# A change to a kernel

A Trainium2 kernel in raw Bass for eight cores. Each change is traced through the code before it is run; then its result is given, and at the end why.

## The inputs

From the reference program:

~~~python
kernel_name = 'mk_prb_d1_jaxref_2048_a9c745'
~~~

The reference program's inputs, by name, type and shape, before any split over the cores:

~~~text
L0_attn_x: float32 [2, 8192, 2048]
L0_attn_Wq: float32 [2048, 2048]
L0_attn_bq: float32 [2048]
L0_attn_Wk: float32 [2048, 512]
L0_attn_bk: float32 [512]
L0_attn_Wv: float32 [2048, 512]
L0_attn_bv: float32 [512]
L0_attn_Wo: float32 [2048, 2048]
L0_attn_bo: float32 [2048]
L0_ffn_wq_gate: int32 [5632, 2048]
L0_ffn_s_gate: float32 [5632]
L0_ffn_wq_up: int32 [5632, 2048]
L0_ffn_s_up: float32 [5632]
L0_ffn_wq_down: int32 [2048, 5632]
L0_ffn_s_down: float32 [2048]
~~~

## The kernel

This version passes the check below. Parts that the changes do not touch are left out, as marked.

~~~python
import contextlib
import math
import numpy as np
import concourse.bass as bass
import concourse.mybir as mybir
from concourse.bass_utils import run_bass_kernel_spmd
F32 = mybir.dt.float32
BF16 = mybir.dt.bfloat16
I32 = mybir.dt.int32
U8 = mybir.dt.uint8
AF = mybir.ActivationFunctionType
ALU = mybir.AluOpType
AX = mybir.AxisListType
T = 8192
D = 2048
OWN = 2048
HID = 5632
NCH = 16
NHT = 44
EXPS = 1.0 / math.sqrt(128.0)
LN_EPS = 1e-5
# ... lines 22 to 42 stand in the diff
    qsin_in = nc.dram_tensor("qsin", [128, OWN], F32, kind="ExternalInput").ap()
# ... lines 44 to 54 stand in the diff
        return nc.alloc_sbuf_tensor_at(name, shape, dt, offset=off).ap()
    BASE = 16896
    A0, B0_, C0, F0 = BASE, BASE + 94208, BASE + 126976, BASE + 159744
    FP = F0
    def fp_(name, shape, dt, nbytes):
        nonlocal FP
        ap = at(name, FP, shape, dt)
        FP += (nbytes + 31) & ~31
        return ap
    masks = fp_("masks_s", [128, 512], F32, 2048)
    bvb = fp_("bvb", [128, 512], F32, 2048)
    bqs = fp_("bqs", [128, 16], F32, 64)
    bks = fp_("bks", [128, 4], F32, 16)
    sgs = fp_("sgs", [128, 44], F32, 176)
    sus = fp_("sus", [128, 44], F32, 176)
    eps_c = fp_("eps_c", [128, 1], F32, 4)
    cb_c = fp_("cb_c", [1, 1], F32, 4)
    mk2 = fp_("mk2", [1, 4], F32, 16)
# ... lines 73 to 89 stand in the diff
    s3c = [fp_(f"s3c{i}", [128, 1], F32, 4) for i in range(2)]
    s4c = [fp_(f"s4c{i}", [128, 1], F32, 4) for i in range(2)]
    mcell = [fp_(f"mcell{i}", [128, 1], F32, 4) for i in range(2)]
    vcell = [fp_(f"vcell{i}", [128, 1], F32, 4) for i in range(2)]
    tcell = [fp_(f"tcell{i}", [128, 1], F32, 4) for i in range(2)]
    rcell = [fp_(f"rcell{i}", [128, 1], F32, 4) for i in range(2)]
    FP = (FP + 63) & ~63
    FL = FP
    assert FL - F0 <= 13312, FL - F0
# ... lines 99 to 109 left out
    wkv_f = at("wkv_f", FL + 16384, [128, 1024], F32)
    rp_a = at("rp_a", FL + 20480, [128, 512], F32)
    rp_b = at("rp_b", FL + 22528, [128, 512], F32)
    rp_c = at("rp_c", FL + 24576, [128, 512], F32)
    tbl = [at(f"tbl{i}", FL + 26624 + 4096 * i, [128, 1024], F32) for i in range(2)]
    sqst = at("sqst", FL + 34816, [128, 1024], F32)
    guT = at("guT", A0, [128, 44 * 1024], BF16)
    gu3 = guT.rearrange("p (a c) -> p a c", a=44)
    xnf = at("xnf", B0_, [128, 16 * 1024], BF16)
# ... lines 119 to 134 stand in the diff
    fstg = [at(f"fstg{i}", A0 + 69888 + 2048 * i, [128, 1024], BF16) for i in range(2)]
    attb = at("attb", A0 + 73984, [128, 8 * 128], BF16)
    sqa = at("sqa", A0 + 76032, [128, 512], BF16)
    xnq = at("xnq", A0 + 77056, [128, 16 * 512], BF16)
    xnq3 = xnq.rearrange("p (a c) -> p a c", a=16)
    qt = at("qt", B0_, [128, 8 * OWN], BF16)
    wqb8 = at("wqb8", C0, [128, 16 * 1024], BF16)
    wqb83 = wqb8.rearrange("p (a c) -> p a c", a=16)
    featT2 = at("featT2", C0, [128, 8 * OWN], BF16)
    f23 = featT2.rearrange("p (a c) -> p a c", a=8)
    ra_a = at("ra_a", FL, [128, 512], F32)
    ra_b = at("ra_b", FL + 2048, [128, 512], F32)
    ra_c = at("ra_c", FL + 4096, [128, 512], F32)
    qrope = at("qrope", FL + 6144, [128, 2 * OWN], F32)
# ... lines 149 to 163 stand in the diff
    AVF = [P[:, o:o + 129] for o in AVOFF]
    with contextlib.ExitStack() as stack:
        def sem(name):
            return stack.enter_context(nc.semaphore(name))
        s_const = sem("const_ld")
# ... lines 169 to 194 left out
        s_km = sem("k_norm_max")
        s_kmax = sem("k_running_max")
# ... lines 197 to 208 stand in the diff
        s_gc = sem("g_cast")
        s_uc = sem("u_cast")
        s_dc = sem("d_cast")
# ... lines 212 to 221 stand in the diff
        s_vh = sem("vh_ld")
# ... lines 223 to 245 left out
        s_att = sem("att_scaled")
# ... lines 247 to 253 stand in the diff
        s_xy_ld = [sem("xy_ld0"), sem("xy_ld1")]
        s_o = sem("o_mm")
# ... lines 256 to 263 stand in the diff
            S_BASE.append(S_BASE[-1] + 16 * qch_ + 16)
        def wait_kv_stage(e):
# ... lines 266 to 270 left out
            e.wait_ge(s_v_st[1], 512)
# ... lines 272 to 280 stand in the diff
                e.wait_ge(s_f_st[0], 256)
# ... lines 282 to 288 stand in the diff
            e.dma_start(out=sel_f[:], in_=sel_in[:, :]).then_inc(s_const, 16)
            e.dma_start(out=masks[:], in_=masks_in[:, :]).then_inc(s_const, 16)
            e.dma_start(out=bqs[:], in_=bq_t[:, :]).then_inc(s_const, 16)
            e.dma_start(out=bks[:], in_=bk_t[:, :]).then_inc(s_const, 16)
# ... lines 293 to 298 stand in the diff
                e.dma_start(out=wkv_f[:, 0:512], in_=wk3[dt]).then_inc(s_wkv_ld, 16)
                e.dma_start(out=wkv_f[:, 512:1024], in_=wv3[dt]).then_inc(s_wkv_ld, 16)
            for r in range(NCH):
# ... lines 302 to 308 left out
                for j in range(4 * r, 4 * r + 4):
                    if j >= 2:
                        e.wait_ge(s_xn, j - 1)
                        e.wait_ge(s_sq, 4 * (j - 1))
# ... lines 313 to 319 stand in the diff
                e.dma_start(out=xnf3[:, :, :],
                            in_=xo_pv[:, :, F * 1024:(F + 1) * 1024]).then_inc(s_xnf, 16)
                for ht in range(NHT):
                    n, pp = F * NHT + ht, ht % 2
                    if n >= 2:
                        e.wait_ge(s_gc, n - 1)
                    e.dma_start(out=wg8[pp][:], in_=wg_d[:, ht]).then_inc(s_g_ld[pp], 16)
# ... lines 327 to 337 stand in the diff
                else:
                    wait_attn(e, 0)
                for gl in range(2):
                    e.dma_start(out=kth[:, gl * T:(gl + 1) * T],
                                in_=kt_scr[2 * H + gl][:, :]).then_inc(s_kv, 16)
                if H == 0:
                    e.dma_start(out=qrope[:, 0:OWN], in_=qcos_in[:, :]).then_inc(s_kv, 16)
                    e.dma_start(out=qrope[:, OWN:2 * OWN], in_=qsin_in[:, :]).then_inc(s_kv, 16)
                for dt in range(16):
                    if dt >= 2:
                        e.wait_ge(s_wqc, 16 * H + dt - 1)
                    e.dma_start(out=wqf[:, (dt % 2) * 1024:(dt % 2) * 1024 + 1024],
                                in_=wq[dt * 128:(dt + 1) * 128, H * 1024:(H + 1) * 1024]
                                ).then_inc(s_wq_ld[dt % 2], 16)
                for qch in range(4):
                    if qch:
                        e.wait_ge(s_q, 32 * H + 8 * qch)
# ... lines 355 to 383 stand in the diff
                e.wait_ge(s_selev, 4 * (r + 1))
# ... lines 385 to 390 left out
                e.wait_ge(s_vev, 4 * (r + 1))
# ... lines 392 to 403 stand in the diff
                    wait_ffn(e)
# ... lines 405 to 416 left out
                                        ).then_inc(s_f_st[pr % 2], 16)
# ... lines 418 to 439 stand in the diff
            e.memset(vst[0][:], 0.0)
# ... lines 441 to 450 left out
            for r in range(NCH):
                rb = r % 2
                for jj in range(4):
# ... lines 454 to 467 left out
                    e.tensor_tensor(out=s3c[ib][:], in0=s3c[ib][:], in1=s4c[ib][:],
                                    op=ALU.add).then_inc(s_ln1, 1)
                    e.wait_ge(s_ln1, j + 1)
                    e.tensor_tensor(out=s2c[ib][:], in0=s2c[ib][:], in1=s3c[ib][:], op=ALU.add)
                    e.tensor_tensor(out=tcell[ib][:], in0=mcell[ib][:], in1=s1c[ib][:],
                                    op=ALU.mult).then_inc(s_ln2, 1)
                    e.wait_ge(s_ln2, j + 1)
                    e.tensor_tensor(out=vcell[ib][:], in0=s2c[ib][:], in1=tcell[ib][:],
                                    op=ALU.subtract).then_inc(s_var, 1)
# ... lines 477 to 479 left out
                    e.tensor_scalar(out=xnb[ib][:], in0=xb[ib][:], scalar1=mcell[ib][:],
                                    scalar2=rcell[ib][:], op0=ALU.subtract,
                                    op1=ALU.mult).then_inc(s_xn, 1)
# ... lines 483 to 496 left out
                for g in range(4):
# ... lines 498 to 501 left out
                    e.tensor_scalar(out=rp_a[:], in0=BK[2 + g % 2], scalar1=bks[:, g:g + 1],
                                    scalar2=None, op0=ALU.add).then_inc(s_kb, 1)
# ... lines 504 to 510 left out
                    e.tensor_tensor(out=rp_b[:], in0=rp_b[:], in1=tbl[rb][:, 512:1024],
                                    op=ALU.mult).then_inc(s_kr1, 1)
                    e.wait_ge(s_kr1, i + 1)
                    e.tensor_tensor(out=ktst[g % 2][:], in0=rp_c[:], in1=rp_b[:],
                                    op=ALU.add).then_inc(s_kt, 1)
                    e.wait_ge(s_kt, i + 1)
                    e.tensor_tensor(out=sqk[:], in0=ktst[g % 2][:], in1=ktst[g % 2][:],
                                    op=ALU.mult).then_inc(s_sqk, 1)
                    e.wait_ge(s_kn, i + 1)
                    e.reduce_max(out=tn[0:1, 0:1], in_=ROW, axis=AX.X).then_inc(s_km, 1)
# ... lines 521 to 523 left out
                for t4 in range(4):
# ... lines 525 to 527 left out
                    for g in range(4):
                        o = g * 516 + t4 * 129
                        vev = e.tensor_tensor(out=vst[rb][:, o:o + 128],
                                              in0=BK[4 + t4 % 2][:, g * 128:(g + 1) * 128],
# ... lines 532 to 584 stand in the diff
                else:
# ... lines 586 to 591 left out
                for qch in range(4):
                    for hl in range(8):
# ... lines 594 to 598 left out
                        e.tensor_scalar(out=ra_a[:], in0=BK[hl % 2], scalar1=bqs[:, h:h + 1],
                                        scalar2=None, op0=ALU.add).then_inc(s_qb, 1)
# ... lines 601 to 605 left out
                        e.tensor_tensor(out=ra_b[:], in0=ra_b[:],
                                        in1=qrope[:, OWN + qch * 512: OWN + (qch + 1) * 512],
                                        op=ALU.mult).then_inc(s_qr1, 1)
                        e.wait_ge(s_qr1, i + 1)
                        qs = qt[:, hl * OWN + qch * 512: hl * OWN + (qch + 1) * 512]
                        e.tensor_tensor(out=qs, in0=ra_c[:], in1=ra_b[:],
                                        op=ALU.add).then_inc(s_qk, 1)
                        e.wait_ge(s_qk, i + 1)
                        e.tensor_tensor(out=sqa[:], in0=qs, in1=qs,
                                        op=ALU.mult).then_inc(s_sqq, 1)
# ... lines 616 to 618 left out
                        if hl % 2 == 1:
# ... lines 620 to 625 left out
                            e.tensor_tensor(out=tn[0:1, 2:3], in0=tn[0:1, 2:3],
                                            in1=mk2[0:1, kg:kg + 1],
                                            op=ALU.mult).then_inc(s_c2, 1)
# ... lines 629 to 633 left out
                            e.tensor_copy(out=ccol[:, ci:ci + 1],
                                          in_=P[:, 3584:3585]).then_inc(s_cc, 1)
                for u in range(16 * H, 16 * H + 16):
# ... lines 637 to 661 left out
                    for hh in range(2):
                        hl = 2 * pr + hh
                        e.wait_ge(s_ft, 2 * u + hh + 1)
                        if H == 0:
                            if hh == 0 and u >= 2:
                                e.wait_ge(s_f_st[pr % 2], 32 * (u // 2))
                            e.tensor_copy(out=fstg[pr % 2][:, hh * 512:(hh + 1) * 512],
                                          in_=P[:, 3584:4096]).then_inc(s_fev, 1)
                        else:
# ... lines 671 to 698 stand in the diff
                    ib = j % 2
# ... lines 700 to 708 left out
                    e.activation(out=rcell[ib][:], in_=vcell[ib][:], func=AF.Ln, bias=eps_c[:],
                                 scale=1.0 / D).then_inc(s_lnv, 1)
                    e.wait_ge(s_lnv, j + 1)
                    e.activation(out=rcell[ib][:], in_=rcell[ib][:], func=AF.Exp,
                                 scale=-0.5).then_inc(s_rstd, 1)
                for i in range(4 * r, 4 * r + 4):
                    e.wait_ge(s_kb, i + 1)
                    e.copy(out=rp_b[0:64, :], in_=rp_a[64:128, :])
                    e.copy(out=rp_b[64:128, :], in_=rp_a[0:64, :]).then_inc(s_krot, 1)
            wait_kv_stage(e)
            for F in range(2):
# ... lines 720 to 738 stand in the diff
                else:
                    wait_attn(e, 0)
                for i in range(32 * H, 32 * H + 32):
                    e.wait_ge(s_qb, i + 1)
                    e.copy(out=ra_b[0:64, :], in_=ra_a[64:128, :])
                    e.copy(out=ra_b[64:128, :], in_=ra_a[0:64, :]).then_inc(s_qrot, 1)
# ... lines 745 to 777 left out
        def tensor_program(e):
            for r in range(NCH):
# ... lines 780 to 813 left out
                for t4 in range(4):
                    if 4 * r + t4 >= 2:
                        e.wait_ge(s_vev, 4 * r + t4 - 1)
                    for dt in range(16):
                        vmm = e.matmul(out=BK[4 + t4 % 2],
# ... lines 819 to 821 left out
                    vmm.then_inc(s_v, 1)
# ... lines 823 to 877 stand in the diff
                    wait_ffn(e)
# ... lines 879 to 923 left out
                for u in range(16 * H, 16 * H + 16):
# ... lines 925 to 947 left out
                    for hh in range(2):
# ... lines 949 to 951 left out
                        for k in range(4):
                            sl = hh * 4 + k
                            ftm = e.matmul(out=P[:, 3584 + k * 128: 3584 + (k + 1) * 128],
                                           lhsT=attb[:, sl * 128:(sl + 1) * 128],
# ... lines 956 to 975 stand in the diff
        blk.gpsimd(gpsimd_program)
# ... lines 977 to 981 left out
def _rope_tables(positions):
# ... lines 983 to 986 left out
    kcos = np.ascontiguousarray(np.concatenate([cos, cos], axis=0).astype(np.float32))
    ksin = np.ascontiguousarray(np.concatenate([-sin, sin], axis=0).astype(np.float32))
    return kcos, ksin
def host_inmaps(L0_attn_x, L0_attn_Wq, L0_attn_bq, L0_attn_Wk, L0_attn_bk,
# ... lines 991 to 994 left out
    wq = np.ascontiguousarray(np.asarray(L0_attn_Wq, dtype=np.float32))
    wk = np.ascontiguousarray(np.asarray(L0_attn_Wk, dtype=np.float32))
    wv = np.ascontiguousarray(np.asarray(L0_attn_Wv, dtype=np.float32))
    wo = np.ascontiguousarray(np.asarray(L0_attn_Wo, dtype=np.float32))
# ... lines 999 to 1001 left out
    bo = np.asarray(L0_attn_bo, dtype=np.float32)
    wg = np.asarray(L0_ffn_wq_gate, dtype=np.int32)
    wu = np.asarray(L0_ffn_wq_up, dtype=np.int32)
    wd = np.asarray(L0_ffn_wq_down, dtype=np.int32)
    sg = np.asarray(L0_ffn_s_gate, dtype=np.float32)
    su = np.asarray(L0_ffn_s_up, dtype=np.float32)
    sd = np.asarray(L0_ffn_s_down, dtype=np.float32)
    wgH = np.ascontiguousarray(
        wg.astype(np.uint8).reshape(44, 128, 16, 128).transpose(3, 0, 2, 1))
# ... lines 1011 to 1024 stand in the diff
    for cid in range(8):
        b, c = cid // 4, cid % 4
        qcos, qsin = _rope_tables(4 * np.arange(OWN) + c)
# ... lines 1028 to 1030 left out
        for dblk in range(4):
            mask[:, dblk * 128:(dblk + 1) * 128] = np.where(
                128 * dblk + kp <= 4 * jq + c, 0.0, -1e9).astype(np.float32)
        sel = np.zeros((128, 32), dtype=np.float32)
# ... lines 1035 to 1044 stand in the diff
def kernel(**inputs):
    in_maps = host_inmaps(**inputs)
    nc = build_program()
    res = run_bass_kernel_spmd(nc, in_maps, core_ids=list(range(8)))
# ... lines 1049 to 1055 stand in the diff
    print("built ok")
~~~

## The check

Each version is built for the chip and then run in the instruction-level simulator with its race detector on. The run must end, and the outputs must be finite and agree with the reference within bounds. A version can fail by a data race, a semaphore race, a deadlock, NaN or inf, wrong values, a read of memory that it has not written, or a refusal by the build. The simulator fills memory that was never written with NaN and refuses most reads of bytes that still belong to an earlier tile.

## Change 1, to the kernel above

~~~diff
--- before.py
+++ after.py
@@ -22,21 +22,21 @@
 def build_program():
     nc = bass.Bass("TRN2", target_bir_lowering=False)
     x_in = nc.dram_tensor("x_full", [T, D], F32, kind="ExternalInput").ap()
-    x_own = nc.dram_tensor("x_own", [OWN, D], F32, kind="ExternalInput").ap()
+    x_ownT = nc.dram_tensor("x_ownT", [16, 128, OWN], F32, kind="ExternalInput").ap()
     wq = nc.dram_tensor("wq", [D, 2048], F32, kind="ExternalInput").ap()
     wk = nc.dram_tensor("wk", [D, 512], F32, kind="ExternalInput").ap()
     wv = nc.dram_tensor("wv", [D, 512], F32, kind="ExternalInput").ap()
-    wo = nc.dram_tensor("wo", [D, D], F32, kind="ExternalInput").ap()
+    wo = nc.dram_tensor("wo_t", [128, 16, 16, 128], F32, kind="ExternalInput").ap()
     bq_t = nc.dram_tensor("bq_t", [128, 16], F32, kind="ExternalInput").ap()
     bk_t = nc.dram_tensor("bk_t", [128, 4], F32, kind="ExternalInput").ap()
     bv_bc = nc.dram_tensor("bv_bc", [128, 512], F32, kind="ExternalInput").ap()
-    bo_bc = nc.dram_tensor("bo_bc", [128, 2048], F32, kind="ExternalInput").ap()
+    bo_t = nc.dram_tensor("bo_t", [128, 16], F32, kind="ExternalInput").ap()
     wg_d = nc.dram_tensor("wg8", [128, 44, 16, 128], U8, kind="ExternalInput").ap()
     wu_d = nc.dram_tensor("wu8", [128, 44, 16, 128], U8, kind="ExternalInput").ap()
-    wd_d = nc.dram_tensor("wd8", [128, 8, 11, 4, 256], U8, kind="ExternalInput").ap()
+    wd_d = nc.dram_tensor("wd8", [128, 16, 44, 128], U8, kind="ExternalInput").ap()
     sg_t = nc.dram_tensor("sg_t", [128, 44], F32, kind="ExternalInput").ap()
     su_t = nc.dram_tensor("su_t", [128, 44], F32, kind="ExternalInput").ap()
-    sd_bc = nc.dram_tensor("sd_bc", [128, 2048], F32, kind="ExternalInput").ap()
+    sd_t = nc.dram_tensor("sd_t", [128, 16], F32, kind="ExternalInput").ap()
     kcos_in = nc.dram_tensor("kcos", [128, T], F32, kind="ExternalInput").ap()
     ksin_in = nc.dram_tensor("ksin", [128, T], F32, kind="ExternalInput").ap()
     qcos_in = nc.dram_tensor("qcos", [128, OWN], F32, kind="ExternalInput").ap()
@@ -44,11 +44,11 @@
     masks_in = nc.dram_tensor("masks", [128, 512], F32, kind="ExternalInput").ap()
     ident_in = nc.dram_tensor("ident", [128, 128], F32, kind="ExternalInput").ap()
     sel_in = nc.dram_tensor("sel", [128, 32], F32, kind="ExternalInput").ap()
-    out = nc.dram_tensor("out", [OWN, D], F32, kind="ExternalOutput").ap()
+    out = nc.dram_tensor("out", [16, 128, OWN], F32, kind="ExternalOutput").ap()
     kt_scr = nc.dram_tensor("kt_scr", [4, 128, T], BF16, kind="Internal").ap()
     v_scr = nc.dram_tensor("v_scr", [4, 128, 64 * 129], BF16, kind="Internal").ap()
     xo_scr = nc.dram_tensor("xo_scr", [16, 128, OWN], BF16, kind="Internal").ap()
-    ff_scr = nc.dram_tensor("ff_scr", [16, 128, D], F32, kind="Internal").ap()
+    ff_scr = nc.dram_tensor("ff_scr", [16, 128, OWN], F32, kind="Internal").ap()
     ft_scr = nc.dram_tensor("ft_scr", [8, 128, OWN], BF16, kind="Internal").ap()
     xo_pv = xo_scr.rearrange("a p c -> p a c")
     def at(name, off, shape, dt):
@@ -73,17 +73,14 @@
     tn = fp_("tn", [1, 8], F32, 32)
     tnb = fp_("tnb", [1, 2], BF16, 4)
     ccol = fp_("ccol", [128, 16], F32, 64)
-    gu128 = fp_("gu128", [128, 8], F32, 32)
     ident_f = fp_("ident_f", [128, 128], F32, 512)
     ident_bf = fp_("ident_bf", [128, 128], BF16, 256)
     sel_f = fp_("sel_f", [128, 32], F32, 128)
     sel_bf = fp_("sel_bf", [128, 32], BF16, 64)
     ones_bf = fp_("ones_bf", [128, 1], BF16, 4)
     negr_bf = fp_("negr_bf", [1, 128], BF16, 256)
-    p128r_bf = fp_("p128r_bf", [1, 128], BF16, 256)
-    m128n = fp_("m128n", [1, 128], BF16, 256)
-    xrow = fp_("xrow", [1, 1024], F32, 4096)
-    xrow_bf = fp_("xrow_bf", [1, 1024], BF16, 2048)
+    sds = fp_("sds", [128, 16], F32, 64)
+    bos = fp_("bos", [128, 16], F32, 64)
     rinv = fp_("rinv", [128, 8], F32, 32)
     s1c = [fp_(f"s1c{i}", [128, 1], F32, 4) for i in range(2)]
     s2c = [fp_(f"s2c{i}", [128, 1], F32, 4) for i in range(2)]
@@ -119,16 +116,12 @@
     xnf3 = xnf.rearrange("p (a c) -> p a c", a=16)
     wgbx = [at(f"wgbx{i}", C0 + 4096 * i, [128, 2048], BF16) for i in range(2)]
     wubx = [at(f"wubx{i}", C0 + 8192 + 4096 * i, [128, 2048], BF16) for i in range(2)]
-    wdbx = at("wdbx", C0 + 16384, [128, 2 * 4 * 264], BF16)
-    wdbx4 = wdbx.rearrange("p (s a c) -> p s a c", s=2, a=4)
-    wg8 = [at(f"wg8_{i}", C0 + 20608 + 2048 * i, [128, 2048], U8) for i in range(2)]
-    wu8 = [at(f"wu8_{i}", C0 + 24704 + 2048 * i, [128, 2048], U8) for i in range(2)]
-    wd8s = [at(f"wd8_{i}", C0 + 28800 + 1024 * i, [128, 1024], U8) for i in range(2)]
-    wd8v = [w.rearrange("p (a c) -> p a c", a=4) for w in wd8s]
-    fgo = [at(f"fgo{i}", FL + 4096 + 2048 * i, [128, 512], F32) for i in range(4)]
-    dst = [at(f"dst{i}", FL + 16384 + 1024 * i, [128, 256], F32) for i in range(2)]
-    sdb = at("sdb", FL + 18432, [128, 2048], F32)
-    dcol = at("dcol", FL + 26624, [128, 8], F32)
+    wg8 = [at(f"wg8_{i}", C0 + 16384 + 2048 * i, [128, 2048], U8) for i in range(2)]
+    wu8 = [at(f"wu8_{i}", C0 + 20480 + 2048 * i, [128, 2048], U8) for i in range(2)]
+    fgo = [at(f"fgo{i}", C0 + 24576 + 2048 * i, [128, 512], F32) for i in range(4)]
+    wd8s = [at(f"wd8_{i}", FL + 5632 * i, [128, 44 * 128], U8) for i in range(2)]
+    wdb = [at(f"wdb{i}", FL + 11264 + 11264 * i, [128, 44 * 128], BF16) for i in range(2)]
+    dst = [at(f"dst{i}", FL + 33792 + 2048 * i, [128, 512], F32) for i in range(2)]
     kth = at("kth", A0, [128, 2 * T], BF16)
     vh = at("vh", A0 + 32768, [128, 2 * 64 * 129], BF16)
     ptb = [at(f"ptb{i}", A0 + 65792 + 2048 * i, [128, 1024], BF16) for i in range(2)]
@@ -149,15 +142,12 @@
     wqf = at("wqf", FL + 22528, [128, 2048], F32)
     featT1 = at("featT1", A0, [128, 8 * OWN], BF16)
     f13 = featT1.rearrange("p (a c) -> p a c", a=8)
-    wobp = [at(f"wob{i}", A0 + 32768 + 16384 * i, [128, 16 * 512], BF16)
-            for i in range(2)]
-    wob3p = [w.rearrange("p (a c) -> p a c", a=16) for w in wobp]
-    wof = [at("wof0", FL, [128, 512], F32),
-           at("wof1", FL + 22528, [128, 512], F32)]
-    xo4 = [at(f"xo4_{i}", FL + 2048 + 2048 * i, [128, 512], F32) for i in range(2)]
-    yf4 = [at(f"yf4_{i}", FL + 6144 + 2048 * i, [128, 512], F32) for i in range(2)]
-    ost = [at(f"ost{i}", FL + 10240 + 2048 * i, [128, 512], F32) for i in range(2)]
-    bob = at("bob", FL + 14336, [128, 2048], F32)
+    W4 = A0 + 32768
+    wof = [at(f"wof{i}", W4 + 8192 * i, [128, 2048], F32) for i in range(2)]
+    wob = [at(f"wob{i}", W4 + 16384 + 4096 * i, [128, 2048], BF16) for i in range(2)]
+    xo4 = [at(f"xo4_{i}", W4 + 24576 + 8192 * i, [128, 2048], F32) for i in range(2)]
+    yf4 = [at(f"yf4_{i}", W4 + 40960 + 8192 * i, [128, 2048], F32) for i in range(2)]
+    ost = [at(f"ost{i}", W4 + 57344 + 8192 * i, [128, 2048], F32) for i in range(2)]
     P = nc.alloc_psum_tensor("P", [128, 4096], F32).ap()
     BK = [P[:, 512 * i: 512 * (i + 1)] for i in range(8)]
     AVOFF = [2048, 2177, 2306, 2560, 2689, 2818, 3072, 3201]
@@ -197,12 +187,7 @@
         s_v = sem("v_mm")
         s_vev = sem("v_evicted")
         s_v_st = [sem("v_st0"), sem("v_st1")]
-        s_sd = sem("sd_ld")
-        s_wdm = sem("wd_ones")
         s_xnf = sem("xnf_ld")
-        s_xr = sem("xrow_mm")
-        s_xrow = sem("xrow_evicted")
-        s_xrb = sem("xrow_bf")
         s_g_ld = [sem("g_ld0"), sem("g_ld1")]
         s_u_ld = [sem("u_ld0"), sem("u_ld1")]
         s_d_ld = [sem("d_ld0"), sem("d_ld1")]
@@ -212,10 +197,8 @@
         s_g = sem("g_mm")
         s_u = sem("u_mm")
         s_gs = sem("g_silu")
-        s_us = sem("u_scaled")
         s_gu = sem("gu")
         s_dm = sem("d_mm")
-        s_dcol = sem("d_col")
         s_dev = sem("d_evicted")
         s_d_st = [sem("d_st0"), sem("d_st1")]
         s_kv = sem("kth_ld")
@@ -247,7 +230,7 @@
         s_ft = sem("att_transposed")
         s_fev = sem("att_evicted")
         s_f_st = [sem("f_st0"), sem("f_st1")]
-        s_p4a = sem("bo_and_even_feat_ld")
+        s_p4a = sem("even_feat_ld")
         s_p4b = sem("odd_feat_ld")
         s_wo_ld = [sem("wo_ld0"), sem("wo_ld1")]
         s_woc = sem("wo_cast")
@@ -256,8 +239,6 @@
         s_oa = sem("xy_added")
         s_oe = sem("o_evicted")
         s_o_st = [sem("out_st0"), sem("out_st1")]
-        def d_mm_count(q, htg, tt):
-            return 18 * q + (htg + 1 if htg < 10 else 10 + tt + 1)
         UNITS = [(H, qch, pr) for H in range(2) for qch in range(4) for pr in range(4)]
         S_BASE = [0]
         for (_, qch_, _) in UNITS:
@@ -272,9 +253,9 @@
             e.wait_ge(s_kmax, 64)
             e.wait_ge(s_vev, 64)
         def wait_ffn(e):
-            e.wait_ge(s_dev, 128)
-            e.wait_ge(s_d_st[0], 1024)
-            e.wait_ge(s_d_st[1], 1024)
+            e.wait_ge(s_dev, 64)
+            e.wait_ge(s_d_st[0], 512)
+            e.wait_ge(s_d_st[1], 512)
         def wait_attn(e, H):
             e.wait_ge(s_fev, 32 * (H + 1))
             if H == 0:
@@ -282,7 +263,6 @@
                 e.wait_ge(s_f_st[1], 256)
         wk3 = wk.rearrange("(a p) f -> a p f", p=128)
         wv3 = wv.rearrange("(a p) f -> a p f", p=128)
-        DT = [P[:, 512 * b: 512 * b + 257] for b in range(8)]
         ROW = P[0:1, 3584:4096]
         def sync_program(e):
             e.dma_start(out=ident_f[:], in_=ident_in[:, :]).then_inc(s_const, 16)
@@ -293,6 +273,8 @@
             e.dma_start(out=sgs[:], in_=sg_t[:, :]).then_inc(s_const, 16)
             e.dma_start(out=sus[:], in_=su_t[:, :]).then_inc(s_const, 16)
             e.dma_start(out=bvb[:], in_=bv_bc[:, :]).then_inc(s_const, 16)
+            e.dma_start(out=sds[:], in_=sd_t[:, :]).then_inc(s_const, 16)
+            e.dma_start(out=bos[:], in_=bo_t[:, :]).then_inc(s_const, 16)
             for dt in range(16):
                 if dt:
                     e.wait_ge(s_wkv, dt)
@@ -313,7 +295,6 @@
                     e.dma_start(out=xb[j % 2][:],
                                 in_=x_in[j * 128:(j + 1) * 128, :]).then_inc(s_x_ld[j % 2], 16)
             wait_kv_stage(e)
-            e.dma_start(out=sdb[:], in_=sd_bc[:, :]).then_inc(s_sd, 16)
             for F in range(2):
                 if F > 0:
                     e.wait_ge(s_u, 88 * F)
@@ -327,11 +308,10 @@
                     if n >= 2:
                         e.wait_ge(s_uc, n - 1)
                     e.dma_start(out=wu8[pp][:], in_=wu_d[:, ht]).then_inc(s_u_ld[pp], 16)
-                for m in range(88 * F, 88 * F + 88):
+                for m in range(16 * F, 16 * F + 16):
                     if m >= 2:
                         e.wait_ge(s_dc, m - 1)
-                    e.dma_start(out=wd8s[m % 2][:],
-                                in_=wd_d[:, (m % 88) // 11, m % 11]).then_inc(s_d_ld[m % 2], 16)
+                    e.dma_start(out=wd8s[m % 2][:], in_=wd_d[:, m % 16]).then_inc(s_d_ld[m % 2], 16)
             for H in range(2):
                 if H == 0:
                     wait_ffn(e)
@@ -355,29 +335,18 @@
                     e.dma_start(out=xnq3[:, :, :],
                                 in_=xo_pv[:, :, qch * 512:(qch + 1) * 512]).then_inc(s_xnq, 16)
             wait_attn(e, 1)
-            e.dma_start(out=bob[:], in_=bo_bc[:, :]).then_inc(s_p4a, 16)
             for ft in range(0, 8, 2):
                 e.dma_start(out=f13[:, ft, :], in_=ft_scr[ft][:, :]).then_inc(s_p4a, 16)
-            for dc in range(4):
-                for ft in range(16):
-                    w = 16 * dc + ft
-                    if w >= 2:
-                        e.wait_ge(s_woc, w - 1)
-                    e.dma_start(out=wof[ft % 2][:, :],
-                                in_=wo[ft * 128:(ft + 1) * 128, dc * 512:(dc + 1) * 512]
-                                ).then_inc(s_wo_ld[ft % 2], 16)
-                for tt in range(16):
-                    o = 16 * dc + tt
-                    if o >= 2:
-                        e.wait_ge(s_oe, o - 1)
-                    e.dma_start(out=xo4[tt % 2][:],
-                                in_=x_own[tt * 128:(tt + 1) * 128, dc * 512:(dc + 1) * 512]
-                                ).then_inc(s_xy_ld[tt % 2], 16)
-                    e.dma_start(out=yf4[tt % 2][:],
-                                in_=ff_scr[tt][:, dc * 512:(dc + 1) * 512]
-                                ).then_inc(s_xy_ld[tt % 2], 16)
-            e.wait_ge(s_o_st[0], 512)
-            e.wait_ge(s_o_st[1], 512)
+            for o in range(16):
+                if o >= 2:
+                    e.wait_ge(s_woc, o - 1)
+                e.dma_start(out=wof[o % 2][:], in_=wo[:, o]).then_inc(s_wo_ld[o % 2], 16)
+                if o >= 2:
+                    e.wait_ge(s_oe, 4 * (o - 1))
+                e.dma_start(out=xo4[o % 2][:], in_=x_ownT[o]).then_inc(s_xy_ld[o % 2], 16)
+                e.dma_start(out=yf4[o % 2][:], in_=ff_scr[o]).then_inc(s_xy_ld[o % 2], 16)
+            e.wait_ge(s_o_st[0], 128)
+            e.wait_ge(s_o_st[1], 128)
         def gpsimd_program(e):
             for r in range(NCH):
                 rb = r % 2
@@ -392,12 +361,12 @@
                 for g in range(4):
                     e.dma_start(out=v_scr[g][:, r * 516:(r + 1) * 516],
                                 in_=vst[rb][:, g * 516:(g + 1) * 516]).then_inc(s_v_st[rb], 16)
-            for q in range(16):
-                F, dc = q // 8, q % 8
-                for tt in range(8):
-                    e.wait_ge(s_dev, 8 * q + tt + 1)
-                    e.dma_start(out=ff_scr[F * 8 + tt][:, dc * 256:(dc + 1) * 256],
-                                in_=dst[tt % 2][:]).then_inc(s_d_st[tt % 2], 16)
+            for m in range(32):
+                F, o = m // 16, m % 16
+                for tc in range(2):
+                    e.wait_ge(s_dev, 2 * m + tc + 1)
+                    e.dma_start(out=ff_scr[o][:, F * 1024 + tc * 512:F * 1024 + (tc + 1) * 512],
+                                in_=dst[tc][:]).then_inc(s_d_st[tc], 16)
             for H in range(2):
                 if H == 0:
                     wait_kv_stage(e)
@@ -418,22 +387,17 @@
             wait_attn(e, 1)
             for ft in range(1, 8, 2):
                 e.dma_start(out=f13[:, ft, :], in_=ft_scr[ft][:, :]).then_inc(s_p4b, 16)
-            for dc in range(4):
-                for tt in range(16):
-                    o = 16 * dc + tt
-                    e.wait_ge(s_oe, o + 1)
-                    e.dma_start(out=out[tt * 128:(tt + 1) * 128, dc * 512:(dc + 1) * 512],
-                                in_=ost[tt % 2][:]).then_inc(s_o_st[tt % 2], 16)
-            e.wait_ge(s_o_st[0], 512)
-            e.wait_ge(s_o_st[1], 512)
+            for o in range(16):
+                e.wait_ge(s_oe, 4 * (o + 1))
+                e.dma_start(out=out[o], in_=ost[o % 2][:]).then_inc(s_o_st[o % 2], 16)
+            e.wait_ge(s_o_st[0], 128)
+            e.wait_ge(s_o_st[1], 128)
         def vector_program(e):
-            e.wait_ge(s_const, 128)
+            e.wait_ge(s_const, 160)
             e.tensor_copy(out=ident_bf[:], in_=ident_f[:])
             e.tensor_copy(out=sel_bf[:], in_=sel_f[:])
             e.memset(ones_bf[:], 1.0)
             e.memset(negr_bf[:], -1.0)
-            e.memset(p128r_bf[:], 128.0)
-            e.memset(m128n[:], -128.0)
             e.memset(eps_c[:], LN_EPS)
             e.memset(cb_c[:], -0.5 * math.log(128.0))
             e.memset(mk2[:], 0.0)
@@ -532,53 +496,42 @@
                                               in1=bvb[:, g * 128:(g + 1) * 128], op=ALU.add)
                     vev.then_inc(s_vev, 1)
             wait_kv_stage(e)
-            e.memset(wdbx[:], 128.0).then_inc(s_wdm, 1)
-            def evict_down(q):
-                dc = q % 8
-                for tt in range(8):
-                    uses = 4 * q + tt // 2
-                    if uses:
-                        e.wait_ge(s_d_st[tt % 2], 16 * uses)
-                    e.wait_ge(s_dcol, 8 * q + tt + 1)
-                    e.scalar_tensor_tensor(out=dst[tt % 2][:], in0=DT[tt][:, 0:256],
-                                           scalar=dcol[:, tt:tt + 1],
-                                           in1=sdb[:, dc * 256:(dc + 1) * 256],
-                                           op0=ALU.subtract, op1=ALU.mult).then_inc(s_dev, 1)
+            def cast_gate_up(n):
+                pp = n % 2
+                e.wait_ge(s_g_ld[pp], 16 * (n // 2 + 1))
+                if n >= 2:
+                    e.wait_ge(s_u, 2 * (n - 1))
+                e.tensor_scalar(out=wgbx[pp][:], in0=wg8[pp][:], scalar1=-128.0, scalar2=None,
+                                op0=ALU.add).then_inc(s_gc, 1)
+                e.wait_ge(s_u_ld[pp], 16 * (n // 2 + 1))
+                e.tensor_scalar(out=wubx[pp][:], in0=wu8[pp][:], scalar1=-128.0, scalar2=None,
+                                op0=ALU.add).then_inc(s_uc, 1)
+            def cast_down(m):
+                e.wait_ge(s_d_ld[m % 2], 16 * (m // 2 + 1))
+                if m >= 2:
+                    e.wait_ge(s_dm, 2 * (m - 1))
+                e.tensor_scalar(out=wdb[m % 2][:], in0=wd8s[m % 2][:], scalar1=-128.0,
+                                scalar2=None, op0=ALU.add).then_inc(s_dc, 1)
+            cast_gate_up(0)
             for F in range(2):
-                for tc in range(2):
-                    e.wait_ge(s_xr, 2 * F + tc + 1)
-                    e.tensor_copy(out=xrow[0:1, tc * 512:(tc + 1) * 512],
-                                  in_=ROW).then_inc(s_xrow, 1)
-                e.wait_ge(s_xrow, 2 * (F + 1))
-                e.tensor_copy(out=xrow_bf[:], in_=xrow[:]).then_inc(s_xrb, 1)
                 for ht in range(NHT):
-                    n, pp = F * NHT + ht, ht % 2
-                    e.wait_ge(s_g_ld[pp], 16 * (n // 2 + 1))
-                    if n >= 2:
-                        e.wait_ge(s_u, 2 * (n - 1))
-                    e.tensor_copy(out=wgbx[pp][:], in_=wg8[pp][:]).then_inc(s_gc, 1)
-                    e.wait_ge(s_u_ld[pp], 16 * (n // 2 + 1))
-                    e.tensor_copy(out=wubx[pp][:], in_=wu8[pp][:]).then_inc(s_uc, 1)
+                    n = F * NHT + ht
+                    if ht + 1 < NHT:
+                        cast_gate_up(n + 1)
+                    else:
+                        cast_down(16 * F)
                     for tc in range(2):
-                        e.wait_ge(s_us, 2 * n + tc + 1)
-                        e.tensor_tensor(out=gu3[:, ht, tc * 512:(tc + 1) * 512],
-                                        in0=fgo[2 * tc][:], in1=fgo[2 * tc + 1][:],
-                                        op=ALU.mult).then_inc(s_gu, 1)
+                        e.wait_ge(s_gs, 2 * n + tc + 1)
+                        e.wait_ge(s_u, 2 * n + tc + 1)
+                        e.scalar_tensor_tensor(out=gu3[:, ht, tc * 512:(tc + 1) * 512],
+                                               in0=BK[4 * (n % 2) + 2 + tc],
+                                               scalar=sus[:, ht:ht + 1],
+                                               in1=fgo[2 * (n % 2) + tc][:],
+                                               op0=ALU.mult, op1=ALU.mult).then_inc(s_gu, 1)
+                for m in range(16 * F + 1, 16 * F + 16):
+                    cast_down(m)
                 if F == 0:
-                    e.wait_ge(s_sd, 16)
-                    e.wait_ge(s_wdm, 1)
-                for dc in range(8):
-                    q = 8 * F + dc
-                    for htg in range(11):
-                        m = 11 * q + htg
-                        e.wait_ge(s_d_ld[m % 2], 16 * (m // 2 + 1))
-                        if m >= 2:
-                            e.wait_ge(s_dm, d_mm_count((m - 2) // 11, (m - 2) % 11, 7))
-                        e.tensor_copy(out=wdbx4[:, m % 2, :, 0:256],
-                                      in_=wd8v[m % 2][:, :, :]).then_inc(s_dc, 1)
-                        if htg == 0 and dc > 0:
-                            evict_down(q - 1)
-                evict_down(8 * F + 7)
+                    cast_gate_up(NHT)
             for H in range(2):
                 if H == 0:
                     wait_ffn(e)
@@ -671,28 +624,27 @@
                             e.tensor_copy(out=f23[:, hl, qch * 512:(qch + 1) * 512],
                                           in_=P[:, 3584:4096]).then_inc(s_fev, 1)
             wait_attn(e, 1)
-            for dc in range(4):
-                for ft in range(16):
-                    w = 16 * dc + ft
-                    e.wait_ge(s_wo_ld[ft % 2], 16 * (w // 2 + 1))
-                    if ft == 0 and dc >= 2:
-                        e.wait_ge(s_o, 16 * (dc - 1))
-                    e.tensor_copy(out=wob3p[dc % 2][:, ft, :],
-                                  in_=wof[ft % 2][:]).then_inc(s_woc, 1)
-                for tt in range(16):
-                    o = 16 * dc + tt
-                    e.wait_ge(s_o, o + 1)
-                    e.wait_ge(s_p4a, 80)
-                    e.wait_ge(s_xy_ld[tt % 2], 32 * (o // 2 + 1))
-                    if o >= 2:
-                        e.wait_ge(s_o_st[tt % 2], 16 * (o // 2))
-                    e.tensor_tensor(out=ost[tt % 2][:], in0=BK[tt % 2],
-                                    in1=bob[:, dc * 512:(dc + 1) * 512], op=ALU.add)
-                    e.tensor_tensor(out=xo4[tt % 2][:], in0=xo4[tt % 2][:], in1=yf4[tt % 2][:],
-                                    op=ALU.add).then_inc(s_oa, 1)
-                    e.wait_ge(s_oa, o + 1)
-                    e.tensor_tensor(out=ost[tt % 2][:], in0=ost[tt % 2][:], in1=xo4[tt % 2][:],
-                                    op=ALU.add).then_inc(s_oe, 1)
+            def cast_wo(o):
+                e.wait_ge(s_wo_ld[o % 2], 16 * (o // 2 + 1))
+                if o >= 2:
+                    e.wait_ge(s_o, 4 * (o - 1))
+                e.tensor_copy(out=wob[o % 2][:], in_=wof[o % 2][:]).then_inc(s_woc, 1)
+            cast_wo(0)
+            for o in range(16):
+                if o < 15:
+                    cast_wo(o + 1)
+                e.wait_ge(s_xy_ld[o % 2], 32 * (o // 2 + 1))
+                e.tensor_tensor(out=xo4[o % 2][:], in0=xo4[o % 2][:], in1=yf4[o % 2][:],
+                                op=ALU.add).then_inc(s_oa, 1)
+                e.wait_ge(s_oa, o + 1)
+                if o >= 2:
+                    e.wait_ge(s_o_st[o % 2], 16 * (o // 2))
+                for tc in range(4):
+                    e.wait_ge(s_o, 4 * o + tc + 1)
+                    e.scalar_tensor_tensor(out=ost[o % 2][:, tc * 512:(tc + 1) * 512],
+                                           in0=BK[4 * (o % 2) + tc], scalar=bos[:, o:o + 1],
+                                           in1=xo4[o % 2][:, tc * 512:(tc + 1) * 512],
+                                           op0=ALU.add, op1=ALU.add).then_inc(s_oe, 1)
         def scalar_program(e):
             for r in range(NCH):
                 for j in range(4 * r, 4 * r + 4):
@@ -720,19 +672,18 @@
                 for ht in range(NHT):
                     n = F * NHT + ht
                     for tc in range(2):
-                        fg, fu = fgo[2 * tc], fgo[2 * tc + 1]
                         e.wait_ge(s_g, 2 * n + tc + 1)
-                        if n:
-                            e.wait_ge(s_gu, 2 * n + tc - 1)
-                        e.activation(out=fg[:], in_=BK[tc], func=AF.Silu,
-                                     scale=sgs[:, ht:ht + 1]).then_inc(s_gs, 1)
-                        e.wait_ge(s_u, 2 * n + tc + 1)
-                        e.mul(out=fu[:], in_=BK[2 + tc],
-                              mul=sus[:, ht:ht + 1]).then_inc(s_us, 1)
-                for q in range(8 * F, 8 * F + 8):
-                    for tt in range(8):
-                        e.wait_ge(s_dm, d_mm_count(q, 10, tt))
-                        e.copy(out=dcol[:, tt:tt + 1], in_=DT[tt][:, 256:257]).then_inc(s_dcol, 1)
+                        if n >= 2:
+                            e.wait_ge(s_gu, 2 * (n - 2) + tc + 1)
+                        e.activation(out=fgo[2 * (n % 2) + tc][:], in_=BK[4 * (n % 2) + tc],
+                                     func=AF.Silu, scale=sgs[:, ht:ht + 1]).then_inc(s_gs, 1)
+                for m in range(16 * F, 16 * F + 16):
+                    for tc in range(2):
+                        e.wait_ge(s_dm, 2 * m + tc + 1)
+                        if m:
+                            e.wait_ge(s_d_st[tc], 16 * m)
+                        e.mul(out=dst[tc][:], in_=BK[2 * (m % 4) + tc],
+                              mul=sds[:, m % 16:m % 16 + 1]).then_inc(s_dev, 1)
             for H in range(2):
                 if H == 0:
                     wait_ffn(e)
@@ -823,55 +774,43 @@
             wait_kv_stage(e)
             for F in range(2):
                 e.wait_ge(s_xnf, 16 * (F + 1))
-                if F:
-                    e.wait_ge(s_dev, 64 * F)
-                for tc in range(2):
-                    if 2 * F + tc:
-                        e.wait_ge(s_xrow, 2 * F + tc)
-                    for dt in range(16):
-                        xr = e.matmul(out=ROW, lhsT=ones_bf[:],
-                                      rhs=xnf3[:, dt, tc * 512:(tc + 1) * 512],
-                                      start=(dt == 0), stop=(dt == 15))
-                    xr.then_inc(s_xr, 1)
-                e.wait_ge(s_xrb, F + 1)
                 for ht in range(NHT):
                     n, pp = F * NHT + ht, ht % 2
+                    b0 = 4 * pp
+                    e.wait_ge(s_gc, n + 1)
+                    if ht >= 2:
+                        e.wait_ge(s_gu, 2 * (n - 1))
+                    elif F:
+                        e.wait_ge(s_dev, 32 * F - 4 + 4 * ht)
+                    for tc in range(2):
+                        for dt in range(16):
+                            gmm = e.matmul(out=BK[b0 + tc],
+                                           lhsT=wgbx[pp][:, dt * 128:(dt + 1) * 128],
+                                           rhs=xnf3[:, dt, tc * 512:(tc + 1) * 512],
+                                           start=(dt == 0), stop=(dt == 15))
+                        gmm.then_inc(s_g, 1)
                     e.wait_ge(s_uc, n + 1)
                     for tc in range(2):
-                        if n:
-                            e.wait_ge(s_gs, 2 * n + tc - 1)
                         for dt in range(16):
-                            e.matmul(out=BK[tc], lhsT=wgbx[pp][:, dt * 128:(dt + 1) * 128],
-                                     rhs=xnf3[:, dt, tc * 512:(tc + 1) * 512],
-                                     start=(dt == 0), stop=False)
-                        e.matmul(out=BK[tc], lhsT=m128n[:],
-                                 rhs=xrow_bf[0:1, tc * 512:(tc + 1) * 512], start=False,
-                                 stop=True).then_inc(s_g, 1)
-                        if n:
-                            e.wait_ge(s_us, 2 * n + tc - 1)
-                        for dt in range(16):
-                            e.matmul(out=BK[2 + tc], lhsT=wubx[pp][:, dt * 128:(dt + 1) * 128],
-                                     rhs=xnf3[:, dt, tc * 512:(tc + 1) * 512],
-                                     start=(dt == 0), stop=False)
-                        e.matmul(out=BK[2 + tc], lhsT=m128n[:],
-                                 rhs=xrow_bf[0:1, tc * 512:(tc + 1) * 512], start=False,
-                                 stop=True).then_inc(s_u, 1)
-                e.wait_ge(s_gu, 88 * (F + 1))
-                for dc in range(8):
-                    q = 8 * F + dc
-                    for htg in range(11):
-                        m = 11 * q + htg
-                        e.wait_ge(s_dc, m + 1)
-                        for tt in range(8):
-                            if htg == 0 and dc > 0:
-                                e.wait_ge(s_dev, 8 * (q - 1) + tt + 1)
-                            for a in range(4):
-                                dmm = e.matmul(
-                                    out=DT[tt],
-                                    lhsT=gu3[:, htg * 4 + a, tt * 128:(tt + 1) * 128],
-                                    rhs=wdbx4[:, m % 2, a, 0:257],
-                                    start=(htg == 0 and a == 0), stop=(htg == 10 and a == 3))
-                            if tt == 7 or htg == 10:
+                            umm = e.matmul(out=BK[b0 + 2 + tc],
+                                           lhsT=wubx[pp][:, dt * 128:(dt + 1) * 128],
+                                           rhs=xnf3[:, dt, tc * 512:(tc + 1) * 512],
+                                           start=(dt == 0), stop=(dt == 15))
+                        umm.then_inc(s_u, 1)
+                for m in range(16 * F, 16 * F + 16):
+                    o = m % 16
+                    e.wait_ge(s_dc, m + 1)
+                    if o >= 4:
+                        e.wait_ge(s_dev, 2 * (m - 3))
+                    for ht in range(NHT):
+                        if o == 0 and (ht == 0 or ht > 40):
+                            e.wait_ge(s_gu, 88 * F + 2 * max(ht + 1, 41))
+                        for tc in range(2):
+                            dmm = e.matmul(out=BK[2 * (o % 4) + tc],
+                                           lhsT=wdb[m % 2][:, ht * 128:(ht + 1) * 128],
+                                           rhs=gu3[:, ht, tc * 512:(tc + 1) * 512],
+                                           start=(ht == 0), stop=(ht == NHT - 1))
+                            if ht == NHT - 1:
                                 dmm.then_inc(s_dm, 1)
             for H in range(2):
                 if H == 0:
@@ -956,20 +895,19 @@
                                            rhs=ident_bf[:], start=(k == 0), stop=(k == 3))
                         ftm.then_inc(s_ft, 1)
             wait_attn(e, 1)
-            e.wait_ge(s_p4a, 80)
+            e.wait_ge(s_p4a, 64)
             e.wait_ge(s_p4b, 64)
-            for dc in range(4):
-                e.wait_ge(s_woc, 16 * (dc + 1))
-                for tt in range(16):
-                    o = 16 * dc + tt
+            for o in range(16):
+                e.wait_ge(s_woc, o + 1)
+                for tc in range(4):
                     if o >= 2:
-                        e.wait_ge(s_oe, o - 1)
+                        e.wait_ge(s_oe, 4 * (o - 2) + tc + 1)
                     for ft in range(16):
                         f3 = f13 if ft < 8 else f23
-                        omm = e.matmul(out=BK[tt % 2],
-                                       lhsT=f3[:, ft % 8, tt * 128:(tt + 1) * 128],
-                                       rhs=wob3p[dc % 2][:, ft, :], start=(ft == 0),
-                                       stop=(ft == 15))
+                        omm = e.matmul(out=BK[4 * (o % 2) + tc],
+                                       lhsT=wob[o % 2][:, ft * 128:(ft + 1) * 128],
+                                       rhs=f3[:, ft % 8, tc * 512:(tc + 1) * 512],
+                                       start=(ft == 0), stop=(ft == 15))
                     omm.then_inc(s_o, 1)
         blk = stack.enter_context(nc.Block())
         blk.sync(sync_program)
@@ -1011,14 +949,15 @@
     wuH = np.ascontiguousarray(
         wu.astype(np.uint8).reshape(44, 128, 16, 128).transpose(3, 0, 2, 1))
     wdH = np.ascontiguousarray(
-        wd.astype(np.uint8).reshape(8, 256, 11, 4, 128).transpose(4, 0, 2, 3, 1))
+        wd.astype(np.uint8).reshape(16, 128, 44, 128).transpose(3, 0, 2, 1))
     bq_t = np.ascontiguousarray(bq.reshape(16, 128).T)
     bk_t = np.ascontiguousarray(bk.reshape(4, 128).T)
     bv_bc = np.ascontiguousarray(np.broadcast_to(bv, (128, 512)))
-    bo_bc = np.ascontiguousarray(np.broadcast_to(bo, (128, 2048)))
+    bo_t = np.ascontiguousarray(bo.reshape(16, 128).T)
+    woH = np.ascontiguousarray(wo.reshape(16, 128, 16, 128).transpose(1, 2, 0, 3))
     sg_t = np.ascontiguousarray(sg.reshape(44, 128).T)
     su_t = np.ascontiguousarray(su.reshape(44, 128).T)
-    sd_bc = np.ascontiguousarray(np.broadcast_to(sd, (128, 2048)))
+    sd_t = np.ascontiguousarray(sd.reshape(16, 128).T)
     kcos, ksin = _rope_tables(np.arange(T))
     ident = np.eye(128, dtype=np.float32)
     in_maps = []
@@ -1035,10 +974,10 @@
         sel[4 * np.arange(32) + c, np.arange(32)] = 1.0
         in_maps.append(dict(
             x_full=np.ascontiguousarray(x[b]),
-            x_own=np.ascontiguousarray(x[b, c::4]),
-            wq=wq, wk=wk, wv=wv, wo=wo, bq_t=bq_t, bk_t=bk_t, bv_bc=bv_bc,
-            bo_bc=bo_bc, wg8=wgH, wu8=wuH, wd8=wdH, sg_t=sg_t, su_t=su_t,
-            sd_bc=sd_bc, kcos=kcos, ksin=ksin, qcos=qcos, qsin=qsin,
+            x_ownT=np.ascontiguousarray(x[b, c::4].T).reshape(16, 128, OWN),
+            wq=wq, wk=wk, wv=wv, wo_t=woH, bq_t=bq_t, bk_t=bk_t, bv_bc=bv_bc,
+            bo_t=bo_t, wg8=wgH, wu8=wuH, wd8=wdH, sg_t=sg_t, su_t=su_t,
+            sd_t=sd_t, kcos=kcos, ksin=ksin, qcos=qcos, qsin=qsin,
             masks=mask, ident=ident, sel=sel,
         ))
     return in_maps
@@ -1049,7 +988,7 @@
     full = np.empty((2, T, D), dtype=np.float32)
     for cid in range(8):
         b, c = cid // 4, cid % 4
-        full[b, c::4] = res.results[cid]["out"]
+        full[b, c::4] = np.asarray(res.results[cid]["out"]).reshape(D, OWN).T
     return full
 if __name__ == "__main__":
     build_program()
~~~

### Trace

**Step 1. The diff in order.**
- Inputs: `x_ownT`, `wo_t`, `bo_t`, `wd8`, `sd_t`, `out` and `ff_scr` become feature-major.
- Constants: `gu128`, `p128r_bf`, `m128n`, `xrow` and `xrow_bf` go; `sds` and `bos` come.
- FFN buffers: `fgo` moves to C0; `wd8s`, `wdb` and `dst` go to FL. The output stage moves to `W4`.
- Semaphores `s_sd`, `s_wdm`, `s_xr`, `s_xrow`, `s_xrb`, `s_us` and `s_dcol` go. `wait_ffn` becomes 64/512/512.
- sync, gpsimd, vector, scalar and tensor: new FFN and output loops; `s_const` wait is 160, `s_p4a` wait is 64.
- Host: new layouts, output transposed back.

**Step 2. Space.** C0: 8192 + 8192 + 4096 + 4096 + 8192 = 32768, exactly up to F0. FL: `wd8s` ends at 11264, `wdb` at 33792, `dst` at 37888; `sqst` already reached 38912. The constants shrink. The worst end is 16896 + 159744 + 13312 + 38912 = 228864, below 229376. `W4` is 73728 bytes from A0+32768, ending at A0+106496, which is 12288 bytes into B0. That is past A0's 94208. Does it hit live data? B0 holds `qt`, read only by attention; `featT2` starts at C0, 20480 bytes further on. Only `ost` crosses, and vector writes it after `wait_attn(e, 1)`.

**Step 3. Constants.** Eight earlier loads make 128, two more make 160, and vector waits for 160. Scalar reads `sds` after `wait_kv_stage`, which needs `s_kmax` from vector, itself behind the 160. The left-out lines are unchanged; whether one names a removed constant cannot be seen.

**Step 4. Host layouts.** `wd.reshape(16,128,44,128).transpose(3,0,2,1)` gives [p, o, ht, c]; `lhsT=wdb[:, ht*128:...]` is hidden by output feature, so `dmm` is features by tokens. `woH` is [p, o, ft, c], and `wob[:, ft*128:...]` matches it. `sd_t` and `bo_t` are indexed by feature block. `x[b, c::4].T` puts own tokens on columns, as in `xo_scr`. The final `.reshape(D, OWN).T` restores them. A 2-D destination with a 3-D source in `wo[:, o]` has the form of `wg_d[:, ht]`, which builds in the printed passing code.

**Step 5. Zero point.** The old code subtracted 128 times a row sum. The new `scalar1=-128.0, op0=ALU.add` on U8 yields integers in -128..127, exact in BF16. The algebra agrees.

**Step 6. Gate/up casts and loads.** `cast_gate_up(n)` for n≥2 waits `s_u >= 2(n-1)`, so both up products of n-2, and the gates before them in PE order, are complete. n=44 waits 86, n=42's last. Load n waits `s_gc >= n-1`, so cast n-2 is done. Every n is cast once: 0 first, n+1 inside, ht=43 skips, and 44 after F=0's downs.

**Step 7. Gate/up banks.** n even uses banks 0 to 3, odd uses 4 to 7. At ht≥2 PE waits `s_gu >= 2(n-1)`, the product of n-2, which itself waited on `s_gs`. At F=1 the wait is 28 for ht=0 and 32 for ht=1. Downs 12 and 13 used banks 0 to 3, needing 28 evictions; 14 and 15 used 4 to 7, needing 32. These match. At F=0, `s_kmax` and `s_vev` of 64 cover the row and V banks; bank 6's earlier use stands in left-out lines, though the old down stage used all eight behind the same stage wait.

**Step 8. The jump from up to down.** Down m=0 writes banks 0 and 1, the gate banks of ht=42. PE waits only `s_gu >= 82` (and 84 from ht=43). Can Silu for ht=42 still be reading? PE also waits `s_dc >= 1`. `cast_down(0)` comes in vector's ht=43 trip, after ht=42's products, which waited `s_gs >= 85` and 86. So Silu 42 has completed before `s_dc` reaches 1. F=1 is the same with 17 and 174.
The `gu3` reads: ht≤40 needs 82, then 84, 86 and 88 at 41, 42, 43. Down 1 to 3 use banks 2 to 7, all after 88. From o=4 on, `s_dev >= 2(m-3)` frees the bank of m-4.

**Step 9. Down buffers.** `cast_down(m)` waits `s_dm >= 2(m-1)`, the end of m-2; m=16 waits 30. Load m waits `s_dc >= m-1`. `s_d_ld` for m=16 is 144, the ninth even load. Scalar writes `dst[tc]` after `s_d_st[tc] >= 16*m`, exactly the m stores issued. Store waits `2m+tc+1`. Totals are 64 and 512, as in `wait_ffn`. Sync's `s_u >= 88` guards the `xnf` reload.

**Step 10. `fgo` and `gu3`.** Silu n waits `s_gu >= 2(n-2)+tc+1`, freeing its slot. Vector's product waits both `s_gs` and `s_u`, with one PSUM operand and one SBUF operand, legal under the Trainium skill's PSUM page. F=1 overwrites `gu3` only after `s_u >= 89`, raised by a PE matmul behind all F=0 downs; the TensorE page states matmuls complete in program order.

**Step 11. Deadlock in the FFN.** Vector's ht=43 trip needs wd load 0, which sync issues after gate/up loads needing `s_gc` and `s_uc` of 42 only. Loads 2 to 15 follow casts 0 to 13. PE F=1 needs cast 44, which vector reaches after cast 15, which needs only down 13. Nothing closes a cycle.

**Step 12. Output stage.** `cast_wo(o)` waits `s_o >= 4(o-1)`. PE's bank wait is `4(o-2)+tc+1`, the matching eviction. Sync loads `xo4`/`yf4` o after `s_oe >= 4(o-1)`, so o-2 is wholly read. At o=2: `s_woc >= 1`, `s_oe >= 4`, `s_xy_ld[0] >= 64`, `s_o_st[0] >= 16`. Vector's `cast_wo(2)` in trip 1 needs sync past o=1, which has no `s_oe` wait. At o=15 sync waits `s_oe >= 56`, trips 0 to 13, while `cast_wo(15)` sits in trip 14 after them. No cycle. `xo4` is read after `s_oa`. Stores total 128 per slot.

**Step 13. Attention remains under `W4`.** `wof`, `xo4` and `yf4` overwrite `vh`, `ptb`, `fstg`, `attb`, `sqa` and `xnq`. Sync first waits `s_fev >= 64`, behind the last transposes on PE, and for H=1 it had waited both `s_f_st` at 256. `s_p4a` has four loads, 64, and PE waits 64 and 64. The removed vector `s_p4a` wait guarded only `bob`.

**Step 14. Weighing.** No fault is found. The riskiest access is down m=0 overwriting banks 0 and 1, closed by `e.wait_ge(s_dc, m + 1)` with `cast_down(16 * F)` placed after ht=42's products. What remains uncertain is the left-out lines. The forecast is a pass.

Verdict before the run: it passes the check (chance of passing: 87 in 100).

### Result

The version passed the check. It also gave the right result on a Trainium2 chip.

## Why change 1 passed

A near version deadlocked:

~~~text
DeadlockException: Deadlock detected!
simulate(): machine quiescent with 5 timeline(s) still parked — deadlock:
  Core 0: PE is stuck at I-45793 (EventSemaphore, just before kernel.py:907): even_feat_ld (Sem186) is 64 and must be >= 80. Everything found on this core that adds to it has run; SP I-953 (DMACopy, kernel.py:339) is the last in program order.
  Core 0: PL is stuck at I-1473 (EventSemaphore, just before kernel.py:392): o_evicted (Sem195) is 0 and must be >= 4. DVE I-9533 (TensorScalarPtr, kernel.py:644) would add 1, but comes 1 instruction after I-9532, where DVE is stuck; 63 more instructions would add to it.
[cut]
~~~

From that version to this one:

~~~diff
--- before.py
+++ after.py
@@ -896,5 +896,5 @@
                         ftm.then_inc(s_ft, 1)
             wait_attn(e, 1)
-            e.wait_ge(s_p4a, 80)
+            e.wait_ge(s_p4a, 64)
             e.wait_ge(s_p4b, 64)
             for o in range(16):
~~~

The place that broke in the near version was the count on `s_p4a`, the semaphore named `even_feat_ld`. The old sync program raised it five times: the `bob` load, then four `f13` loads from `for ft in range(0, 8, 2)`. That makes 80. Change 1 drops the `bob` load because the bias now sits in `bos`, loaded under `s_const`. Four increments of 16 remain, so the total is 64.

The line that keeps this right is `e.wait_ge(s_p4a, 64)` in the tensor program. The near version kept 80 there. Its message says that semaphore "is 64 and must be >= 80" and that everything which adds to it has run. PE therefore never starts the output matmuls. PL is parked on `o_evicted` at 0, needing 4. DVE is stuck one instruction before the first `scalar_tensor_tensor` that would raise it, likely at `e.wait_ge(s_o, 4 * o + tc + 1)`.

The rule comes from the code and the message: a wait must not exceed the sum of the increments that still exist. 64 is also the full sum, so all four even loads have landed. The Trainium skill's page on DMA says only the full count means that. The passing version also ran correctly on a chip.

The trace in hindsight. The forecast was right. Step 13 holds the deciding check: "`s_p4a` has four loads, 64, and PE waits 64 and 64", with the removed vector wait guarding only `bob`. Step 14 ranked another place as riskiest, the first down product over banks 0 and 1. Its closure recounts correctly: the casts for the down stage follow the products of ht=42, which waited `s_gs` at 85 and 86.

Steps 3 and 7 leaned on left-out lines, for removed constant names and for the earlier use of bank 6. The simulator pass settles both for the check: the build found every name and no race was reported. The correct chip run agrees with the result.

To carry over. When a change removes or moves a DMA that raised a shared semaphore, recount the remaining increments and compare every wait on that semaphore, on every engine, with the new sum.
